# A change to a kernel

A Trainium2 kernel in raw Bass. Each change is traced through the code before it is run; then its result is given, and at the end why.

## The inputs

The reference program's inputs, by name, type and shape:

~~~text
x: float32 [8, 512, 256]
ctx_1024: float32 [8, 1024, 256]
mask_BxSxS2_bk0: bool [8, 512, 1024]
L0_xattn_w_q: float32 [256, 256]
L0_xattn_w_k: float32 [256, 256]
L0_xattn_w_v: float32 [256, 256]
L0_xattn_w_o: float32 [256, 256]
L0_ffn_w_router: float32 [256]
L0_ffn_W_qkv: float32 [768, 256]
L0_ffn_W_out: float32 [256, 256]
L0_ffn_g1: float32 [256]
L0_ffn_g2: float32 [256]
L0_ffn_W1: float32 [682, 256]
L0_ffn_W2: float32 [682, 256]
L0_ffn_W3: float32 [256, 682]
~~~

## The kernel

This version passes the check below. Parts that the changes do not touch are left out, as marked.

~~~python
from contextlib import ExitStack
import concourse.bass as bass
from concourse import mybir
P = 128
B = 8
S = 512
SK = 1024
D = 256
H = 16
HD = D // H
HV = HD + 1
KC = D // P
QT = S // P
# ... lines 14 to 20 left out
N_PAIR = 3
CAP = 128
DFF = 682
FT = 6
# ... lines 25 to 31 left out
I32 = mybir.dt.int32
ALU = mybir.AluOpType
ACT = mybir.ActivationFunctionType
# ... lines 35 to 60 stand in the diff
             ("P", "xT0", 15, False), ("P", "xT1", 17, False), ("P", "V2", 18, False), ("P", "Q0", 19, False),
             ("P", "V3", 21, False), ("P", "Q1", 23, False)]
ACT_SLOT_0 = [("I", "K10", 2), ("I", "K11", 4), ("P", "K00", 8), ("P", "K01", 9), ("P", "K10", 10), ("P", "K11", 11),
# ... lines 64 to 84 stand in the diff
        sb = lambda name, shape, dt=F32: top.enter_context(nc.sbuf_tensor(name, shape, dt))
        sem = lambda name: top.enter_context(nc.semaphore(name))
        pair_bank = [top.enter_context(nc.psum_tensor(f"pair_bank{i}", [P, 2, 512], F32)) for i in range(N_PAIR)]
        o_bank = top.enter_context(nc.psum_tensor("o_bank", [P, 512], F32))
        m_bank = top.enter_context(nc.psum_tensor("m_bank", [P, 512], F32))
        bank = [pair_bank[i // 2][:, i % 2] for i in range(2 * N_PAIR)] + [o_bank[:], m_bank[:]]
# ... lines 91 to 93 left out
        before = sb("before", [P, QT, S], BF16)
        block_of = sb("block_of", [P, H8])
        parity = sb("parity", [P, 2])
        causal = sb("causal", [P, CAP])
        neg_half = sb("neg_half", [P, QT])
        wq, wk, wv = (sb(n, [P, KC, D]) for n in ("wq_sb", "wk_sb", "wv_sb"))
        wo = sb("wo", [P, KC, D])
        wqkv = sb("wqkv", [P, KC, 3 * D])
        wout = sb("wout", [P, KC, D])
        w1, w2 = (sb(n, [P, KC, FT * P]) for n in ("w1", "w2"))
# ... lines 104 to 114 left out
        probs = [sb(f"probs{i}", [P, HG, S]) for i in range(2)]
# ... lines 116 to 119 left out
        xn_t = sb("xn_t", [P, KC, S])
        o_blk = sb("o_blk", [P, S])
        o_nrm = sb("o_nrm", [P, S])
# ... lines 123 to 131 stand in the diff
        score, rank = sb("score", [P, QT]), sb("rank", [P, QT, 2])
# ... lines 133 to 139 stand in the diff
        ms = sb("ms", [P, 4])
        hid = sb("hid", [P, D])
        hid_t = sb("hid_t", [P, KC, CAP])
        hid2_t = sb("hid2_t", [P, KC, CAP])
# ... lines 144 to 151 left out
        att = sb("att", [P, D])
# ... lines 153 to 158 left out
        flags_i = sb("flags_i", [1, 1], I32)
        w_in = {n: sem(f"{n}_in") for n in ("wk", "wv", "wq", "ffn_w", "rows")}
        before_set, spare_done = sem("before_set"), sem("spare_done")
        consts, w_zero, w_perm, valid_ready, valid_t = (
            sem("consts"), sem("w_zero"), sem("w_perm"), sem("valid_ready"), sem("valid_t"))
        ctx_ready, ctx_free, x_ready, x_free = sem("ctx_ready"), sem("ctx_free"), sem("x_ready"), sem("x_free")
        mask_ready, mask_free, differ_ready = sem("mask_ready"), sem("mask_free"), sem("differ_ready")
        var_ready, rstd_ready, xn_ready, xT_sb = sem("var_ready"), sem("rstd_ready"), sem("xn_ready"), sem("xT_sb")
# ... lines 167 to 185 stand in the diff
            sp.sem_inc(ctx_free, -1)
            sp.dma_start(ctx_in[:], io["ctxT"][b].rearrange("(c p) k -> p c k", p=P)).then_inc(ctx_ready, 16)
        def load_x(sp, b):
# ... lines 189 to 191 left out
        def load_residual(sp, b):
            sp.wait_ge(x1_free, 1)
            sp.sem_inc(x1_free, -1)
            sp.dma_start(x1[:], io["x"][b].rearrange("(t p) d -> p t d", p=P)).then_inc(xres_in, 16)
        def load_mask(sp, b):
            sp.wait_ge(mask_free, 1)
# ... lines 198 to 212 stand in the diff
            return last
        strips = [slice(j, j + 32) for j in range(0, P, 32)]
        def product(dst, pairs, begins=True, ends=True):
            for n, (a, c) in enumerate(pairs):
                for j in strips:
                    last = nc.tensor.matmul(dst[j], a[:, j], c, start=(begins and n == 0),
                                            stop=(ends and n == len(pairs) - 1))
            return last
        def share(part, n):
            return range(n) if part is None else range(part * n // 2, (part + 1) * n // 2)
# ... lines 223 to 226 left out
        def take_bank(pe, i):
            pe.wait_ge(bank_free[i], 1)
            pe.sem_inc(bank_free[i], -1)
            return bank[i]
        def pe_project(pe, stage, i, part=None):
            if stage[0] == "K":
# ... lines 233 to 239 left out
                if part != 0:
                    last.then_inc(done["K"], 1)
            elif stage[0] == "V":
                n = int(stage[1])
                dst = take_bank(pe, i)
                for e in range(2):
                    t = 2 * n + e
                    last = product(dst[:, e * D:(e + 1) * D],
                                   [(ctx_in[:, c, t * P:(t + 1) * P], wv[:, c, :]) for c in range(KC)])
                last.then_inc(done["V"], 1)
            elif stage[0:2] == "xT":
# ... lines 251 to 253 left out
                    pe.sem_inc(xn_ready, -1)
                dst = take_bank(pe, i)
                transposes(dst, [xn[:, t, c * P:(c + 1) * P] for t in range(QT)]).then_inc(done["xT"], 1)
            elif stage[0] == "Q":
                m = int(stage[1])
                if m == 0:
                    pe.wait_ge(xT_sb, 2)
                    pe.sem_inc(xT_sb, -2)
                dst = take_bank(pe, i)
                product(dst, [(wq[:, c, m * P:(m + 1) * P], xn_t[:, c]) for c in range(KC)]).then_inc(done["Q"], 1)
        def pe_ffn(pe, stage, i, part=None):
            if stage in ("wo0", "wo1"):
                pr = int(stage[2])
                if pr == 0:
                    pe.wait_ge(o_t_ready, 2)
                    pe.sem_inc(o_t_ready, -2)
                dst = take_bank(pe, i)
                for e in range(2):
                    t = 2 * pr + e
                    last = product(dst[:, e * D:(e + 1) * D], [(o_t[:, m, t * P:(t + 1) * P], wo[:, m]) for m in range(M2)])
                last.then_inc(done["wo"], 1)
            elif stage == "spread":
                pe.wait_ge(score_ready, 1)
                pe.sem_inc(score_ready, -1)
                dst = take_bank(pe, i)
                transposes(dst, [score[:, t:t + 1].broadcast_to([P, P]) for t in range(QT)]).then_inc(done["spread"], 1)
            elif stage == "gather":
# ... lines 281 to 290 stand in the diff
                dst = take_bank(pe, i)
                transposes(dst, [hid[:, c * P:(c + 1) * P] for c in range(KC)]).then_inc(done["hidT"], 1)
            elif stage == "kq":
                pe.wait_ge(hidT_sb, 1)
                pe.sem_inc(hidT_sb, -1)
                dst = take_bank(pe, i)
                for n, first in enumerate((D, D + P, 0, P)):
                    last = product(dst[:, n * CAP:(n + 1) * CAP],
                                   [(wqkv[:, c, first:first + P], hid_t[:, c]) for c in range(KC)])
                last.then_inc(done["kq"], 1)
            elif stage == "v":
                dst = take_bank(pe, i)
                product(dst[:, 0:D], [(hid_t[:, c], wqkv[:, c, 2 * D:3 * D]) for c in range(KC)]).then_inc(done["v"], 1)
            elif stage == "pv":
# ... lines 305 to 315 left out
                last.then_inc(done["pv"], 1)
            elif stage == "wout":
# ... lines 318 to 320 left out
                product(dst[:, 0:D], [(os_t[:, m], wout[:, m]) for m in range(M2)]).then_inc(done["wout"], 1)
            elif stage == "hid2T":
# ... lines 323 to 325 left out
                transposes(dst, [x_res[:, c * P:(c + 1) * P] for c in range(KC)]).then_inc(done["hid2T"], 1)
            elif stage in ("u0", "u1", "w0", "w1"):
# ... lines 328 to 332 left out
                dst = take_bank(pe, i)
                for f in range(3):
                    last = product(dst[:, f * P:(f + 1) * P],
                                   [(w[:, c, (3 * r + f) * P:(3 * r + f + 1) * P], hid2_t[:, c]) for c in range(KC)])
                last.then_inc(done[stage[0]], 1)
            elif stage == "down":
                pe.wait_ge(gate_ready, 2 if part is None else 1)
                pe.sem_inc(gate_ready, -2 if part is None else -1)
                dst = bank[i] if part == 1 else take_bank(pe, i)
# ... lines 342 to 359 stand in the diff
                pe.sem_inc(checks_ready, -1)
                nc.tensor.matmul(bank[i][0:1, 0:3], ones_col[:], checks[:], start=True, stop=True).then_inc(done["flag"], 1)
# ... lines 362 to 367 left out
        def ring(b, s, e, after=0):
# ... lines 369 to 423 left out
        def act_project(act, stage, b, i):
            if stage[0] == "K":
                m, half = int(stage[1]), int(stage[2])
                act.wait_ge(done["K"], 1)
                act.sem_inc(done["K"], -1)
                nc.scalar.activation(k_sb[b % 2][:, m, half * 512:(half + 1) * 512], bank[i], ACT.Copy
                                     ).then_inc(bank_free[i], 1)
                act.drain().then_inc(k_sb_ready, 1)
            elif stage[0:2] == "xT":
                c = int(stage[2])
                act.wait_ge(done["xT"], 1)
                act.sem_inc(done["xT"], -1)
                nc.scalar.activation(xn_t[:, c], bank[i], ACT.Copy).then_inc(bank_free[i], 1)
                act.drain().then_inc(xT_sb, 1)
            elif stage == "differ":
# ... lines 439 to 442 left out
        def act_ffn(act, stage, i):
            if stage == "spread":
                act.wait_ge(done["spread"], 1)
# ... lines 446 to 456 stand in the diff
                nc.scalar.activation(hid_t[:], bank[i][:, 0:D].rearrange("p (c k) -> p c k", c=KC), ACT.Copy
                                     ).then_inc(bank_free[i], 1)
                act.drain().then_inc(hidT_sb, 1)
            elif stage == "v":
                act.wait_ge(done["v"], 1)
                act.sem_inc(done["v"], -1)
                nc.scalar.activation(by_head(v_s[:])[:, :, 0:HD], bank[i][:, 0:D].rearrange("p (h d) -> p h d", h=H), ACT.Copy
                                     ).then_inc(bank_free[i], 1)
                act.drain().then_inc(v_s_ready, 1)
            elif stage == "hid2T":
                act.wait_ge(done["hid2T"], 1)
                act.sem_inc(done["hid2T"], -1)
                nc.scalar.activation(hid2_t[:], bank[i][:, 0:D].rearrange("p (c k) -> p c k", c=KC), ACT.Copy
                                     ).then_inc(bank_free[i], 1)
                act.drain().then_inc(hid2T_sb, 1)
            elif stage in ("u0", "u1"):
# ... lines 473 to 477 left out
                nc.scalar.activation(half_tanh[r][:], bank[i][:, 0:3 * P], ACT.Tanh, scale=0.5).then_inc(tanh_ready, 1)
# ... lines 479 to 501 left out
        def dve_project(dve, stage, b, i, ok, general=False):
# ... lines 503 to 522 left out
            elif stage[0] == "V":
                n = int(stage[1])
                dve.wait_ge(done["V"], 1)
                dve.sem_inc(done["V"], -1)
# ... lines 527 to 534 left out
                last.then_inc(bank_free[i], 1)
# ... lines 536 to 538 left out
            elif stage[0] == "Q":
                m = int(stage[1])
                dve.wait_ge(done["Q"], 1)
                dve.sem_inc(done["Q"], -1)
                for par in range(2):
                    last = nc.vector.tensor_scalar(q_sb[b % 2][:, m, par], bank[i], parity[:, par:par + 1], None, ALU.mult)
                last.then_inc(bank_free[i], 1)
                dve.drain().then_inc(q_sb_ready, 1)
        def square_sum(dve, src, col):
            nc.vector.scalar_tensor_tensor(out=squares[:], in0=src, scalar=1.0, in1=src, op0=ALU.mult, op1=ALU.mult,
                                           accum_out=ms[:, col:col + 1])
# ... lines 550 to 556 stand in the diff
                    dve.wait_ge(xres_in, 16)
                    dve.sem_inc(xres_in, -16)
                dve.wait_ge(done["wo"], 1)
                dve.sem_inc(done["wo"], -1)
                nc.vector.tensor_tensor(x1[:, 2 * pr:2 * pr + 2], x1[:, 2 * pr:2 * pr + 2],
                                        bank[i].rearrange("p (t d) -> p t d", t=2), ALU.add).then_inc(bank_free[i], 1)
                dve.drain()
                for t in (2 * pr, 2 * pr + 1):
                    nc.vector.bn_stats(stats2[:, t], x1[:, t])
# ... lines 566 to 570 left out
            elif stage == "y":
# ... lines 572 to 580 left out
                dve.drain().then_inc(score_ready, 1)
            elif stage in ("rank0", "rank1", "rank2", "rank3"):
                t = int(stage[4])
                if t == 0:
                    dve.wait_ge(all_ready, 1)
                    dve.sem_inc(all_ready, -1)
# ... lines 587 to 595 left out
                if t == QT - 1:
                    dve.drain()
                    select(t)
                    dve.drain().then_inc(sel_ready, 1)
# ... lines 600 to 615 stand in the diff
                nc.vector.tensor_copy(k_f[:], bank[i][:, 0:D].rearrange("p (m k) -> p m k", m=M2))
                for par in range(2):
                    last = nc.vector.tensor_scalar(q_f[:, :, par], bank[i][:, D:2 * D].rearrange("p (m k) -> p m k", m=M2),
                                                   parity[:, par:par + 1], None, ALU.mult)
                last.then_inc(bank_free[i], 1)
                dve.drain().then_inc(kq_sb, 1)
            elif stage == "pv":
                dve.wait_ge(done["pv"], 1)
                dve.sem_inc(done["pv"], -1)
                nc.vector.transpose(o_blk[:], bank[i]).then_inc(bank_free[i], 1)
# ... lines 626 to 636 left out
            elif stage == "wout":
                dve.wait_ge(done["wout"], 1)
                dve.sem_inc(done["wout"], -1)
# ... lines 640 to 642 left out
                nc.vector.tensor_copy(att[:], bank[i][:, 0:D]).then_inc(bank_free[i], 1)
# ... lines 644 to 647 left out
            elif stage in ("u0", "u1"):
# ... lines 649 to 651 left out
                nc.vector.scalar_tensor_tensor(out=silu2[r][:], in0=half_tanh[r][:], scalar=1.0, in1=bank[i][:, 0:3 * P],
                                               op0=ALU.add, op1=ALU.mult).then_inc(bank_free[i], 1)
                dve.drain().then_inc(tanh_free, 1)
            elif stage in ("w0", "w1"):
# ... lines 656 to 658 left out
                nc.vector.scalar_tensor_tensor(out=gate[:, 3 * r:3 * r + 3].rearrange("p f k -> p (f k)"), in0=bank[i][:, 0:3 * P],
                                               scalar=0.5, in1=silu2[r][:], op0=ALU.mult, op1=ALU.mult
                                               ).then_inc(bank_free[i], 1)
                dve.drain().then_inc(gate_ready, 1)
            elif stage == "check":
                nc.vector.tensor_scalar(ties[0][:, 0:B * S // 32], inv_f[:].rearrange("p b c -> p (b c)"), DEN_LOW, None,
                                        ALU.is_ge)
                dve.drain()
                nc.vector.scalar_tensor_tensor(out=ties[0][:, 0:B * S // 32], in0=inv_f[:].rearrange("p b c -> p (b c)"),
                                               scalar=DEN_HIGH, in1=ties[0][:, 0:B * S // 32], op0=ALU.is_le, op1=ALU.mult,
                                               accum_out=checks[:, 2:3])
                dve.drain().then_inc(checks_ready, 1)
            elif stage == "down":
                dve.wait_ge(done["down"], 1)
# ... lines 673 to 689 stand in the diff
                pool.sem_inc(var_ready, -1)
                nc.gpsimd.tensor_scalar(veps[:], mv[:, :, 1], LN_EPS, None, ALU.add)
                pool.drain()
                nc.gpsimd.tensor_tensor(rstd[:], veps[:], neg_half[:], ALU.pow).then_inc(rstd_ready, 1)
            elif stage == "differ":
                pool.wait_ge(mask_ready, 32)
                pool.sem_inc(mask_ready, -32)
                first = mask_row[:].bitcast(I32)
                for t in range(QT):
                    last = nc.gpsimd.tensor_tensor(mask_words[:, t * WORDS:(t + 1) * WORDS], mask_words[:, t * WORDS:(t + 1) * WORDS],
                                                   first, ALU.subtract)
                last.then_inc(differ_ready, 1)
        def pool_ffn(pool, stage):
            if stage == "var":
                pool.wait_ge(var2_ready, 1)
                pool.sem_inc(var2_ready, -1)
                nc.gpsimd.tensor_scalar(veps2[:], mv2[:, :, 1], LN_EPS, None, ALU.add)
                pool.drain()
                nc.gpsimd.tensor_tensor(rstd2[:], veps2[:], neg_half[:], ALU.pow).then_inc(rstd2_ready, 1)
            elif stage == "causal":
                for e in range(2):
                    pool.wait_ge(pf_ready, 1)
                    pool.sem_inc(pf_ready, -1)
                    half = p_f[:, 2 * e:2 * e + 2].rearrange("p r m a k -> p (r m a) k")
# ... lines 714 to 719 stand in the diff
                pool.sem_inc(ms_ready, -1)
                nc.gpsimd.tensor_scalar(ms[:, col + 1:col + 2], ms[:, col:col + 1], 1.0 / D, RMS_EPS, ALU.mult, ALU.add)
                pool.drain()
                nc.gpsimd.tensor_tensor(ms[:, col:col + 1], ms[:, col + 1:col + 2], neg_half[:, 0:1], ALU.pow
                                        ).then_inc(rms_ready, 1)
        def slots(b, table):
            has = {"A": b > 0, "F": b > 0, "N": True, "P": b < B - 1, "I": True}
            return [e[1:] + (e[0],) for e in table if has[e[0]]]
        with ExitStack() as ctx:
# ... lines 729 to 735 left out
            def _(sp):
# ... lines 737 to 753 left out
                sp.dma_start(wo[:], io["woT"].rearrange("(c p) n -> p c n", p=P)).then_inc(w_in["ffn_w"], 16)
                sp.dma_start(wqkv[:], io["wqkvT"].rearrange("(c p) n -> p c n", p=P)).then_inc(w_in["ffn_w"], 16)
                sp.dma_start(wout[:], io["woutT"].rearrange("(c p) n -> p c n", p=P)).then_inc(w_in["ffn_w"], 16)
                sp.dma_start(w1[:, :, 0:DFF], io["w1T"].rearrange("(c p) n -> p c n", p=P)).then_inc(w_in["ffn_w"], 16)
# ... lines 758 to 764 left out
                for b in range(B):
                    if b + 2 < B:
# ... lines 767 to 781 stand in the diff
                nc.gpsimd.memset(before[:], 1.0).then_inc(before_set, 1)
                nc.gpsimd.memset(ident[:], 0.0)
                nc.gpsimd.memset(neg_half[:], -0.5)
                nc.gpsimd.memset(causal[:], 0.0)
# ... lines 786 to 790 left out
                nc.gpsimd.affine_select(out=ident[:], in_=ident[:], compare_op=ALU.not_equal, fill=1.0, base=0,
                                        pattern=[[-1, P]], channel_multiplier=1)
                nc.gpsimd.affine_select(out=block_of[:], in_=block_of[:], compare_op=ALU.is_ge, fill=0.0,
                                        base=0, pattern=[[-HD, H8]], channel_multiplier=1)
                pool.drain()
                nc.gpsimd.affine_select(out=block_of[:], in_=block_of[:], compare_op=ALU.is_gt, fill=0.0,
                                        base=HD, pattern=[[HD, H8]], channel_multiplier=-1)
                pool.drain().then_inc(consts, 1)
                pool_project(pool, "var")
                nc.gpsimd.memset(w1[:, :, DFF:], 0.0)
                nc.gpsimd.memset(w2[:, :, DFF:], 0.0)
                nc.gpsimd.memset(w3[:, DFF // P], 0.0)
# ... lines 803 to 808 stand in the diff
                for t in range(QT):
                    nc.gpsimd.affine_select(out=before[:, t], in_=before[:, t], compare_op=ALU.is_gt, fill=0.0,
                                            base=t * P, pattern=[[-1, S]], channel_multiplier=1)
                nc.gpsimd.affine_select(out=causal[:], in_=causal[:], compare_op=ALU.is_ge, fill=-1e30,
                                        base=0, pattern=[[-1, CAP]], channel_multiplier=1)
                pool.drain().then_inc(consts, 1)
                pool_project(pool, "differ")
                for b in range(B):
                    for stage, kind in slots(b, POOL_ORDER):
                        if kind == "F":
                            pool_ffn(pool, stage)
                        else:
                            pool_project(pool, stage)
                for stage in POOL_FFN:
                    pool_ffn(pool, stage)
            @block.scalar
            def _(act):
                for n, (w, s) in enumerate(((wk, "wk"), (wq, "wq"))):
                    act.wait_ge(w_in[s], 16)
                    for c in range(KC):
                        nc.scalar.activation(w[:, c].rearrange("p (m h d) -> p m h d", m=M2, h=H8),
                                             w_perm_in[n][:, c].rearrange("p (m d h) -> p m h d", m=M2, h=H8), ACT.Copy)
                    act.drain().then_inc(w_perm, 1)
                for stage in ("K00", "xT0", "xT1", "K01"):
                    act_project(act, stage, 0, BANK_FIRST[stage])
                for b in range(B):
# ... lines 835 to 845 left out
                for stage in ACT_FFN:
                    if stage == "fs":
                        act_ffn_scores(act, B - 1, STEPS - 1)
                    else:
                        act_ffn(act, stage, BANK_LAST[stage])
            @block.vector
            def _(dve):
                for s in bank_free:
                    dve.sem_inc(s, 1)
                for s in s_free:
                    dve.sem_inc(s, 1)
# ... lines 857 to 863 stand in the diff
                dve_project(dve, "xn", 0, MISC, None)
                dve_project(dve, "Q0", 0, BANK_FIRST["Q0"], None)
                dve.wait_ge(w_in["rows"], 16 * B)
                nc.vector.tensor_scalar(rows[:], rows_u8[:], -1.0, 1.0, ALU.mult, ALU.add).then_inc(valid_ready, 1)
                dve.wait_ge(valid_t, 1)
                nc.vector.tensor_copy(valid[:].rearrange("p b t -> p (b t)"), bank[BANK_FIRST["valid"]][:, 0:B * KT]
                                      ).then_inc(bank_free[BANK_FIRST["valid"]], 1)
# ... lines 871 to 888 left out
                for stage in ("wo0", "wo1", "y"):
                    dve_ffn(dve, stage, B - 1, BANK_LAST.get(stage, MISC))
# ... lines 891 to 894 left out
                                               in1=ties[0][:], op0=ALU.is_le, op1=ALU.mult, accum_out=checks[:, 0:1])
                dve.wait_ge(mask_free, 1)
# ... lines 897 to 903 stand in the diff
                nc.vector.tensor_scalar(flags[0:1, 0:1], bank[BANK_LAST["flag"]][0:1, 0:1], float(P * B * G * S // 32), None,
                                        ALU.not_equal)
                nc.vector.tensor_scalar(flags[0:1, 1:2], bank[BANK_LAST["flag"]][0:1, 1:2], 0.0, None, ALU.is_gt)
                nc.vector.tensor_scalar(flags[0:1, 2:3], bank[BANK_LAST["flag"]][0:1, 2:3], float(P * B * S // 32), None,
# ... lines 908 to 912 left out
            def _(pe):
                def stage_part(name):
                    return name.split(":")[0], MISC, int(name.split(":")[1]) if ":" in name else None
                def valid_keys():
# ... lines 917 to 920 left out
                    nc.tensor.transpose(dst[:, 0:B * KT], rows[:], ident[0:B * KT, 0:B * KT]).then_inc(valid_t, 1)
# ... lines 922 to 932 left out
                for i in range(2 * N_PAIR):
                    pe.wait_ge(bank_free[i], 1)
# ... lines 935 to 961 left out
                for stage in PE_FFN:
# ... lines 963 to 968 left out
                    else:
                        name, _, part = stage_part(stage)
                        pe_ffn(pe, name, BANK_LAST[name], part)
        with ExitStack() as ctx:
# ... lines 973 to 983 left out
            sc = va[1][:].rearrange("p t n -> p (t n)")[:, 0:H * CAP].rearrange("p (h k) -> p h k", h=H)
# ... lines 985 to 992 left out
            def pe_ffn_max(pe, stage, i):
# ... lines 994 to 1001 left out
                if stage[0:2] == "sc":
                    m, e = n // 2, n % 2
                    nc.tensor.matmul(dst, q_f[:, m, 0], k_block[:, m, 4 * e:4 * e + 4, :], start=True, stop=True
                                     ).then_inc(done["sc"], 1)
                else:
                    transposes(dst, [sc[:, h] for h in range(4 * n, 4 * n + 4)]).then_inc(done["pT"], 1)
            def act_ffn_max(act, stage, i):
                if stage in ("exp0", "exp1"):
# ... lines 1010 to 1013 left out
                    nc.scalar.activation(sc[:, half], sc[:, half], ACT.Exp, scale=HD ** -0.5).then_inc(pr_ready, 1)
                else:
                    n = int(stage[2])
                    act.wait_ge(done["pT"], 1)
                    act.sem_inc(done["pT"], -1)
                    nc.scalar.activation(p_f[:, 2 * (n % 2):2 * (n % 2) + 2, n // 2],
                                         bank[i].rearrange("p (r a k) -> p r a k", r=2, a=2), ACT.Copy
                                         ).then_inc(bank_free[i], 1)
# ... lines 1022 to 1024 left out
            def dve_ffn_max(dve, stage, i):
                if stage == "kq":
                    dve.wait_ge(done["kq"], 1)
                    dve.sem_inc(done["kq"], -1)
# ... lines 1029 to 1032 left out
                    nc.vector.tensor_copy(q_f[:, :, 0], bank[i][:, D:2 * D].rearrange("p (m k) -> p m k", m=M2)
                                          ).then_inc(bank_free[i], 1)
                    dve.drain().then_inc(kq_sb, 1)
                elif stage[0:2] == "sc":
                    n = int(stage[2])
                    dve.wait_ge(done["sc"], 1)
                    dve.sem_inc(done["sc"], -1)
                    nc.vector.tensor_tensor(sc[:, 4 * n:4 * n + 4], bank[i].rearrange("p (h k) -> p h k", h=4),
                                            causal[:].unsqueeze(1).broadcast_to([P, 4, CAP]), ALU.add
                                            ).then_inc(bank_free[i], 1)
# ... lines 1043 to 1051 left out
            def _(sp):
                general = sp.value_load(flags_i[0:1, 0:1], min_val=0, max_val=1)
                with sp.If(general == 1):
                    with sp.Fori(0, B) as b:
                        load_x(sp, b)
                        load_ctx(sp, b)
# ... lines 1058 to 1064 stand in the diff
                with pool.If(general == 1):
                    with pool.Fori(0, B) as b:
                        pool_project(pool, "var")
                        for stage in POOL_FFN_MAX:
                            pool_ffn(pool, stage)
            @block.scalar
            def _(act):
                general = act.value_load(flags_i[0:1, 0:1], min_val=0, max_val=1)
                with act.If(general == 1):
                    with act.Fori(0, B) as b:
                        for stage in ("K00", "K01", "K10", "K11", "xT0", "xT1"):
                            act_project(act, stage, 0, MISC)
# ... lines 1077 to 1082 left out
                        for stage in ACT_FFN_MAX:
                            if stage[0:2] in ("ex", "pT"):
                                act_ffn_max(act, stage, MISC)
                            else:
                                act_ffn(act, stage, MISC)
            @block.vector
            def _(dve):
                general = dve.value_load(flags_i[0:1, 0:1], min_val=0, max_val=1)
# ... lines 1091 to 1096 stand in the diff
                        dve.sem_inc(m_read[i], 1)
                    with dve.Fori(0, B) as b:
                        dve_project(dve, "stats", 0, MISC, None)
# ... lines 1100 to 1103 left out
                        nc.vector.tensor_reduce(masked[:], mask_bf, op=ALU.add, axis=AX.X)
# ... lines 1105 to 1123 left out
                        nc.vector.tensor_copy(neg_rows[0:H, :], bank[MISC][0:H, :]).then_inc(bank_free[MISC], 1)
                        dve.drain().then_inc(neg_rows_set, 1)
                        for g in range(G):
                            dve.drain()
# ... lines 1128 to 1134 stand in the diff
                        dve.drain()
            @block.tensor
            def _(pe):
                general = pe.value_load(flags_i[0:1, 0:1], min_val=0, max_val=1)
                with pe.If(general == 1):
                    pe.wait_ge(lower_set, 1)
                    pe.sem_inc(lower_set, -1)
                    with pe.Fori(0, B) as b:
# ... lines 1143 to 1236 left out
~~~

## The check

Each version is built for the chip and then run in the instruction-level simulator with its race detector on. The run must end, and the outputs must be finite and agree with the reference within bounds. A version can fail by a data race, a semaphore race, a deadlock, NaN or inf, wrong values, a read of memory that it has not written, or a refusal by the build. The simulator fills memory that was never written with NaN and refuses most reads of bytes that still belong to an earlier tile.

## Change 1, to the kernel above

~~~diff
--- before.py
+++ after.py
@@ -35,26 +35,24 @@
 AX = mybir.AxisListType
 MISC = 7
 BANK_FIRST = {"xT0": 0, "xT1": 1, "K00": 2, "Q0": 3, "K01": 4, "valid": MISC}
-BANK_LAST = {"wo0": 0, "wo1": 1, "spread": 7, "gather": 0, "selT": 1, "hidT": 7, "kq": 0, "v": 1, "pv": 7, "wout": 0,
-             "hid2T": 1, "flag": 6, "u0": 7, "w0": 0, "u1": 1, "w1": 2, "down": 3, "scat1": 4, "scat0": 5}
+BANK_LAST = {"wo0": 0, "wo1": 1, "spread": 7, "gather": 0, "hidT": 7, "kq": 0, "v": 1, "pv": 7, "wout": 0,
+             "hid2T": 1, "flag": 6, "u0": 7, "w0": 0, "u1": 1, "w1": 2, "down": 3}
 FS_STEP = 16
 PE_SLOT = [("P", "K00", 0, False), ("P", "K01", 1, False), ("F", "wo0", 2, False), ("F", "wo1", 3, False),
            ("P", "V0", 4, True), ("P", "K10", 5, False), ("F", "spread", 6, False), ("P", "K11:0", 7, False), ("P", "K11:1", 8, False),
-           ("P", "xT0", 9, False), ("P", "xT1", 10, False), ("F", "gather", 11, False), ("F", "selT", 12, False),
+           ("P", "xT0", 9, False), ("P", "xT1", 10, False), ("F", "gather", 11, False), ("P", "V1", 12, False),
            ("F", "hidT", 13, False), ("F", "kq", 14, False), ("F", "v", 15, False),
-           ("F", "fs", FS_STEP, False), ("P", "Q0", 16, False), ("P", "V1", 17, False), ("P", "V2", 18, False),
-           ("F", "pv", 19, False), ("P", "Q1", 20, False), ("F", "wout", 21, False), ("P", "V3", 22, False),
-           ("F", "hid2T", 23, False),
+           ("F", "fs", FS_STEP, False), ("P", "Q0:0", 17, False), ("P", "Q0:1", 18, False), ("F", "pv", 19, False),
+           ("P", "V2", 20, False), ("F", "wout", 21, False), ("P", "V3", 22, False), ("F", "hid2T", 23, False),
            ("F", "u0", 24, False), ("F", "w0", 25, False), ("F", "u1", 26, False), ("F", "w1", 27, False),
-           ("F", "down:0", 28, False), ("F", "down:1", 29, False), ("F", "scat1", 30, False), ("F", "scat0", 31, False)]
+           ("F", "down:0", 28, False), ("F", "down:1", 29, False), ("P", "Q1:0", 30, False), ("P", "Q1:1", 31, False)]
 ACT_SLOT = [("P", "K00", 0), ("P", "K01", 1), ("P", "K10", 5), ("F", "spread", 6), ("P", "K11", 8), ("P", "xT0", 9),
-            ("P", "xT1", 10), ("F", "selT", 12), ("F", "hidT", 13), ("F", "v", 15), ("F", "fs", FS_STEP), ("P", "differ", 21),
+            ("P", "xT1", 10), ("F", "hidT", 13), ("F", "v", 15), ("F", "fs", FS_STEP), ("P", "differ", 21),
             ("F", "hid2T", 23), ("F", "u0", 24), ("F", "u1", 26)]
 DVE_ORDER = [("A", "norm3"), ("F", "wo0"), ("F", "wo1"), ("P", "V0"), ("F", "y"), ("P", "stats"), ("P", "xn"), ("F", "rank0"),
-             ("N", "norm0"), ("F", "rank1"), ("F", "rank2"), ("F", "rank3"), ("F", "gather"), ("F", "base"),
-             ("F", "kq"), ("N", "norm1"), ("P", "Q0"), ("P", "V1"), ("P", "V2"), ("F", "pv"), ("P", "Q1"), ("F", "wout"),
-             ("P", "V3"), ("N", "norm2"), ("F", "u0"), ("F", "w0"), ("F", "u1"), ("F", "w1"), ("F", "down"), ("F", "scat1"),
-             ("F", "scat0")]
+             ("N", "norm0"), ("F", "rank1"), ("F", "rank2"), ("F", "rank3"), ("F", "gather"), ("P", "V1"), ("F", "base"),
+             ("F", "kq"), ("N", "norm1"), ("P", "Q0"), ("F", "pv"), ("P", "V2"), ("F", "wout"), ("P", "V3"),
+             ("N", "norm2"), ("F", "u0"), ("F", "w0"), ("F", "u1"), ("F", "w1"), ("F", "down"), ("P", "Q1")]
 PE_SLOT_0 = [("I", "valid", 0, False), ("I", "V0", 0, False), ("I", "V1", 1, False), ("I", "K10", 2, False),
              ("I", "V2", 3, False), ("I", "K11", 4, False), ("I", "V3", 5, False), ("I", "Q1", 6, False), ("P", "K00", 8, False), ("P", "K01", 9, False),
              ("P", "K10", 10, False), ("P", "K11", 11, False), ("P", "V0", 12, False), ("P", "V1", 13, False),
@@ -64,21 +62,21 @@
               ("P", "xT0", 15), ("P", "xT1", 17), ("P", "differ", 20)]
 DVE_ORDER_0 = [("I", "V0"), ("I", "V1"), ("I", "V2"), ("I", "V3"), ("I", "Q1"), ("P", "stats"), ("N", "norm0"), ("P", "xn"), ("P", "V0"),
                ("P", "V1"), ("N", "norm1"), ("P", "V2"), ("P", "Q0"), ("P", "V3"), ("P", "Q1"), ("N", "norm2")]
-POOL_ORDER = [("F", "var"), ("P", "var"), ("F", "rms0"), ("F", "causal"), ("F", "rms1"), ("P", "differ")]
-PE_FFN = ["wo0", "wo1", "spread", "gather", "selT", "hidT", "kq", "v", "fs", "pv", "wout", "hid2T", "flag", "u0", "w0", "u1",
-          "w1", "down:0", "down:1", "scat1", "scat0"]
-ACT_FFN = ["spread", "selT", "hidT", "v", "fs", "hid2T", "u0", "u1"]
-DVE_FFN = ["wo0", "wo1", "y", "rank0", "rank1", "rank2", "rank3", "gather", "kq", "base", "pv", "wout", "check", "u0", "w0", "u1", "w1",
-           "down", "scat1", "scat0"]
-POOL_FFN = ["var", "rms0", "causal", "rms1"]
+POOL_ORDER = [("F", "var"), ("P", "var"), ("F", "rms0"), ("F", "causal"), ("F", "rms1"), ("P", "differ"), ("F", "add")]
+PE_FFN = ["wo0", "wo1", "spread", "gather", "hidT", "kq", "v", "fs", "pv", "wout", "hid2T", "flag", "u0", "w0", "u1",
+          "w1", "down:0", "down:1"]
+ACT_FFN = ["spread", "hidT", "v", "fs", "hid2T", "u0", "u1"]
+DVE_FFN = ["wo0", "wo1", "y", "rank0", "rank1", "rank2", "rank3", "gather", "base", "kq", "pv", "wout", "check", "u0", "w0", "u1", "w1",
+           "down"]
+POOL_FFN = ["var", "rms0", "causal", "rms1", "add"]
 SPARE = {"wo0": 12, "spread": 24, "gather": 36, "hidT": 10, "pv": 14, "wout": 6, "hid2T": 10}
 SPARE_FIRST = 18
 SPARE_Q0 = 10
-PE_FFN_MAX = ["wo0", "wo1", "spread", "gather", "selT", "hidT", "kq", "v", "sc0", "sc1", "sc2", "sc3", "pT0", "pT1", "pT2", "pT3",
-              "pv", "wout", "hid2T", "u0", "w0", "u1", "w1", "down", "scat1", "scat0"]
-ACT_FFN_MAX = ["spread", "selT", "hidT", "v", "exp0", "exp1", "pT0", "pT1", "pT2", "pT3", "hid2T", "u0", "u1"]
+PE_FFN_MAX = ["wo0", "wo1", "spread", "gather", "hidT", "kq", "v", "sc0", "sc1", "sc2", "sc3", "pT0", "pT1", "pT2", "pT3",
+              "pv", "wout", "hid2T", "u0", "w0", "u1", "w1", "down"]
+ACT_FFN_MAX = ["spread", "hidT", "v", "exp0", "exp1", "pT0", "pT1", "pT2", "pT3", "hid2T", "u0", "u1"]
 DVE_FFN_MAX = ["wo0", "wo1", "y", "rank0", "rank1", "rank2", "rank3", "gather", "base", "kq", "sc0", "sc1", "soft0", "sc2", "sc3", "soft1",
-               "pv", "wout", "u0", "w0", "u1", "w1", "down", "scat1", "scat0"]
+               "pv", "wout", "u0", "w0", "u1", "w1", "down"]
 POOL_FFN_MAX = ["var", "rms0", "rms1"]
 def program(nc, io, out):
     with ExitStack() as top:
@@ -123,9 +121,11 @@
         o_t = sb("o_t", [P, KC, S])
         inv_all = sb("inv_all", [P, B * G, S // 32])
         x1 = sb("x1", [P, QT, D])
-        y = sb("y", [P, QT, D])
+        y_tok = sb("y_tok", [P, QT, D + 1])
+        y = y_tok[:, :, 0:D]
+        row_of = sb("row_of", [P, 1], I32)
+        first_row = sb("first_row", [P, 1])
         base = sb("base", [P, QT, D])
-        out_sb = sb("out_sb", [P, QT, D])
         stats2 = sb("stats2", [P, QT, 6])
         mv2 = sb("mv2", [P, QT, 2])
         veps2, rstd2 = sb("veps2", [P, QT]), sb("rstd2", [P, QT])
@@ -133,7 +133,6 @@
         all_scores = sb("all_scores", [P, S])
         ties = [sb(f"ties{i}", [P, S]) for i in range(2)]
         sel = sb("sel", [P, QT, CAP])
-        sel_t = sb("sel_t", [P, S])
         x_sel = sb("x_sel", [P, D])
         x_res = sb("x_res", [P, D])
         squares = sb("squares", [P, D])
@@ -167,19 +166,19 @@
         k_sb_ready, v_sb_ready, q_sb_ready = sem("k_sb_ready"), sem("v_sb_ready"), sem("q_sb_ready")
         bank_free = [sem(f"bank_free{i}") for i in range(8)]
         done = {n: sem(f"{n}_done") for n in (
-            "K", "V", "xT", "Q", "wo", "spread", "gather", "selT", "hidT", "kq", "v", "sc", "pT", "pv", "wout", "hid2T", "u",
-            "w", "down", "scat", "flag")}
+            "K", "V", "xT", "Q", "wo", "spread", "gather", "hidT", "kq", "v", "sc", "pT", "pv", "wout", "hid2T", "u",
+            "w", "down", "flag")}
         s_ready, s_free = [sem(f"s_ready{i}") for i in range(N_PAIR)], [sem(f"s_free{i}") for i in range(N_PAIR)]
         o_ready, o_free, o_t_ready = sem("o_ready"), sem("o_free"), sem("o_t_ready")
         xres_in, x1_free = sem("xres_in"), sem("x1_free")
         var2_ready, rstd2_ready = sem("var2_ready"), sem("rstd2_ready")
-        score_ready, all_ready, sel_ready, selT_sb = sem("score_ready"), sem("all_ready"), sem("sel_ready"), sem("selT_sb")
+        score_ready, all_ready, sel_ready, added = sem("score_ready"), sem("all_ready"), sem("sel_ready"), sem("added")
         ms_ready, rms_ready, hid_ready, hidT_sb = sem("ms_ready"), sem("rms_ready"), sem("hid_ready"), sem("hidT_sb")
         v_s_ready, kq_sb, pf_ready, pf_causal = sem("v_s_ready"), sem("kq_sb"), sem("pf_ready"), sem("pf_causal")
         os_ready, hid2_ready, hid2T_sb = sem("os_ready"), sem("hid2_ready"), sem("hid2T_sb")
         tanh_ready, tanh_free, gate_ready, delta_ready = (
             sem("tanh_ready"), sem("tanh_free"), sem("gate_ready"), sem("delta_ready"))
-        out_ready, out_stored, checks_ready = sem("out_ready"), sem("out_stored"), sem("checks_ready")
+        base_ready, base_stored, checks_ready = sem("base_ready"), sem("base_stored"), sem("checks_ready")
         by_head = lambda t: t[:, 0:H * HV].rearrange("p (h c) -> p h c", c=HV)
         def load_ctx(sp, b):
             sp.wait_ge(ctx_free, 1)
@@ -198,15 +197,9 @@
             sp.sem_inc(mask_free, -1)
             sp.dma_start(mask_in[:], io["mask"][b].rearrange("(t p) k -> p t k", p=P)).then_inc(mask_ready, 16)
         def store(sp, b):
-            sp.wait_ge(out_ready, 1)
-            sp.sem_inc(out_ready, -1)
-            sp.dma_start(out[b].rearrange("(t p) d -> p t d", p=P), out_sb[:]).then_inc(out_stored, 16)
-        def store_last(sp, b):
-            for pr in (1, 0):
-                sp.wait_ge(out_ready, 1)
-                sp.sem_inc(out_ready, -1)
-                sp.dma_start(out[b].rearrange("(t p) d -> p t d", p=P)[:, 2 * pr:2 * pr + 2], out_sb[:, 2 * pr:2 * pr + 2]
-                             ).then_inc(out_stored, 16)
+            sp.wait_ge(base_ready, 1)
+            sp.sem_inc(base_ready, -1)
+            sp.dma_start(out[b].rearrange("(t p) d -> p t d", p=P), base[:]).then_inc(base_stored, 16)
         def transposes(dst, srcs):
             for n, src in enumerate(srcs):
                 last = nc.tensor.transpose(dst[:, n * P:(n + 1) * P], src, ident[:])
@@ -281,10 +274,7 @@
                 pe.wait_ge(sel_ready, 1)
                 pe.sem_inc(sel_ready, -1)
                 dst = take_bank(pe, i)
-                product(dst[:, 0:D], [(sel[:, t], y[:, t]) for t in range(QT)]).then_inc(done["gather"], 1)
-            elif stage == "selT":
-                dst = take_bank(pe, i)
-                transposes(dst, [sel[:, t] for t in range(QT)]).then_inc(done["selT"], 1)
+                product(dst[:, 0:D + 1], [(sel[:, t], y_tok[:, t]) for t in range(QT)]).then_inc(done["gather"], 1)
             elif stage == "hidT":
                 pe.wait_ge(hid_ready, 1)
                 pe.sem_inc(hid_ready, -1)
@@ -342,18 +332,6 @@
                 last = product(dst[:, 0:D], [(gate[:, f], w3[:, f]) for f in share(part, FT)], part != 1, part != 0)
                 if part != 0:
                     last.then_inc(done["down"], 1)
-            elif stage in ("scat1", "scat0"):
-                pr = int(stage[4])
-                if pr == 1:
-                    pe.wait_ge(delta_ready, 1)
-                    pe.sem_inc(delta_ready, -1)
-                    pe.wait_ge(selT_sb, 1)
-                    pe.sem_inc(selT_sb, -1)
-                dst = take_bank(pe, i)
-                for e in range(2):
-                    t = 2 * pr + e
-                    last = product(dst[:, e * D:(e + 1) * D], [(sel_t[:, t * P:(t + 1) * P], att[:])])
-                last.then_inc(done["scat"], 1)
             elif stage == "flag":
                 pe.wait_ge(o_free, 1)
                 pe.wait_ge(checks_ready, 1)
@@ -446,11 +424,6 @@
                 act.sem_inc(done["spread"], -1)
                 nc.scalar.activation(all_scores[:], bank[i], ACT.Copy).then_inc(bank_free[i], 1)
                 act.drain().then_inc(all_ready, 1)
-            elif stage == "selT":
-                act.wait_ge(done["selT"], 1)
-                act.sem_inc(done["selT"], -1)
-                nc.scalar.activation(sel_t[:], bank[i], ACT.Copy).then_inc(bank_free[i], 1)
-                act.drain().then_inc(selT_sb, 1)
             elif stage == "hidT":
                 act.wait_ge(done["hidT"], 1)
                 act.sem_inc(done["hidT"], -1)
@@ -550,7 +523,7 @@
             dve.drain().then_inc(ms_ready, 1)
         def select(t):
             nc.vector.tensor_scalar(sel[:, t], iota_r[:], rank[:, t, 0:1], rank[:, t, 1:2], ALU.subtract, ALU.is_equal)
-        def dve_ffn(dve, stage, b, i, halves=False):
+        def dve_ffn(dve, stage, b, i):
             if stage in ("wo0", "wo1"):
                 pr = int(stage[2])
                 if pr == 0:
@@ -600,16 +573,22 @@
             elif stage == "gather":
                 dve.wait_ge(done["gather"], 1)
                 dve.sem_inc(done["gather"], -1)
-                nc.vector.tensor_copy(x_sel[:], bank[i][:, 0:D]).then_inc(bank_free[i], 1)
+                nc.vector.tensor_copy(x_sel[:], bank[i][:, 0:D])
                 dve.drain()
                 square_sum(dve, x_sel[:], 0)
+                dve.wait_ge(added, 16)
+                dve.sem_inc(added, -16)
+                nc.vector.tensor_scalar(row_of[:], bank[i][:, D:D + 1], first_row[:], None, ALU.add).then_inc(bank_free[i], 1)
+                dve.drain()
+                nc.vector.tensor_scalar(first_row[:], first_row[:], float(S), None, ALU.add)
                 dve.wait_ge(rms_ready, 1)
                 dve.sem_inc(rms_ready, -1)
                 nc.vector.scalar_tensor_tensor(out=hid[:], in0=x_sel[:], scalar=ms[:, 0:1], in1=g1_b[:],
                                                op0=ALU.mult, op1=ALU.mult).then_inc(hid_ready, 1)
             elif stage == "base":
-                nc.vector.tensor_tensor(base[:], x1[:], y[:], ALU.add)
+                nc.vector.tensor_tensor(base[:], x1[:], y, ALU.add)
                 dve.drain().then_inc(x1_free, 1)
+                dve.drain().then_inc(base_ready, 1)
             elif stage == "kq":
                 dve.wait_ge(done["kq"], 1)
                 dve.sem_inc(done["kq"], -1)
@@ -673,17 +652,6 @@
                 dve.sem_inc(done["down"], -1)
                 nc.vector.tensor_tensor(att[:], att[:], bank[i][:, 0:D], ALU.add).then_inc(bank_free[i], 1)
                 dve.drain().then_inc(delta_ready, 1)
-            elif stage in ("scat1", "scat0"):
-                pr = int(stage[4])
-                if pr == 1:
-                    dve.wait_ge(out_stored, 16)
-                    dve.sem_inc(out_stored, -16)
-                dve.wait_ge(done["scat"], 1)
-                dve.sem_inc(done["scat"], -1)
-                nc.vector.tensor_tensor(out_sb[:, 2 * pr:2 * pr + 2], base[:, 2 * pr:2 * pr + 2],
-                                        bank[i].rearrange("p (t d) -> p t d", t=2), ALU.add).then_inc(bank_free[i], 1)
-                if pr == 0 or halves:
-                    dve.drain().then_inc(out_ready, 1)
         def pool_project(pool, stage):
             if stage == "var":
                 pool.wait_ge(var_ready, 1)
@@ -714,6 +682,13 @@
                     last = nc.gpsimd.affine_select(out=half, in_=half, compare_op=ALU.is_ge, fill=0.0, base=0,
                                                    pattern=[[0, H8], [1, CAP]], channel_multiplier=-1)
                 last.then_inc(pf_causal, 1)
+            elif stage == "add":
+                pool.wait_ge(delta_ready, 1)
+                pool.sem_inc(delta_ready, -1)
+                pool.wait_ge(base_stored, 16)
+                pool.sem_inc(base_stored, -16)
+                nc.gpsimd.indirect_dma_start(out.rearrange("b s d -> (b s) d"), bass.IndirectOffsetOnAxis(row_of[:, 0:1], 0),
+                                             att[:], None, compute_op=ALU.add).then_inc(added, 16)
             elif stage in ("rms0", "rms1"):
                 col = 2 * int(stage[3])
                 pool.wait_ge(ms_ready, 1)
@@ -767,15 +742,13 @@
                         load_x(sp, b + 2)
                     if b > 0:
                         load_residual(sp, b)
+                        store(sp, b - 1)
                     if b + 1 < B:
                         load_mask_and_row(b + 1)
                     if b + 2 < B:
                         load_ctx(sp, b + 2)
-                    if b > 0:
-                        store(sp, b - 1)
-                store_last(sp, B - 1)
-                sp.wait_ge(out_stored, 32)
-                sp.sem_inc(out_stored, -16)
+                store(sp, B - 1)
+                sp.wait_ge(added, 16)
             N_FFN_W = 10
             @block.gpsimd
             def _(pool):
@@ -803,6 +776,8 @@
                 pool.drain().then_inc(w_zero, 1)
                 nc.gpsimd.memset(va[1][:, :, H * HV:], 1.0)
                 nc.gpsimd.memset(v_s[:], 1.0)
+                nc.gpsimd.iota(y_tok[:, :, D], pattern=[[P, QT]], base=0, channel_multiplier=1,
+                               allow_small_or_imprecise_dtypes=True)
                 nc.gpsimd.iota(iota_r[:], pattern=[[1, CAP]], base=0, channel_multiplier=0,
                                allow_small_or_imprecise_dtypes=True)
                 pool.wait_ge(spare_done, 1)
@@ -857,7 +832,8 @@
                 for s in (ctx_free, x_free, mask_free, o_free, x1_free):
                     dve.sem_inc(s, 1)
                 dve.sem_inc(tanh_free, 2)
-                dve.sem_inc(out_stored, 16)
+                dve.sem_inc(added, 16)
+                nc.vector.memset(first_row[:], 0.0)
                 dve_project(dve, "stats", 0, MISC, None)
                 dve.wait_ge(consts, 1)
                 nc.vector.tensor_reduce(parity[:], block_of[:].rearrange("p (h a) -> p a h", a=2), op=ALU.add, axis=AX.X)
@@ -897,7 +873,7 @@
                 nc.vector.tensor_reduce(checks[:, 1:2], differs[:], op=ALU.add, axis=AX.X)
                 dve.drain()
                 for stage in DVE_FFN[3:]:
-                    dve_ffn(dve, stage, B - 1, BANK_LAST.get(stage, MISC), halves=True)
+                    dve_ffn(dve, stage, B - 1, BANK_LAST.get(stage, MISC))
                     dve.drain()
                 dve.wait_ge(done["flag"], 1)
                 dve.sem_inc(done["flag"], -1)
@@ -1058,7 +1034,7 @@
                         load_mask(sp, b)
                         load_residual(sp, b)
                         store(sp, b)
-                    sp.wait_ge(out_stored, 16)
+                    sp.wait_ge(added, 16)
             @block.gpsimd
             def _(pool):
                 general = pool.value_load(flags_i[0:1, 0:1], min_val=0, max_val=1)
@@ -1091,6 +1067,7 @@
                 with dve.If(general == 1):
                     nc.vector.tensor_scalar(lower[:], ident[:], -BIG, None, ALU.mult)
                     nc.vector.memset(neg_rows, 0.0)
+                    nc.vector.memset(first_row[:], 0.0)
                     dve.drain().then_inc(lower_set, 1)
                     for i in range(2):
                         dve.sem_inc(g_read[i], 1)
@@ -1128,7 +1105,7 @@
                             dve_norm(dve, 0, g)
                         for stage in DVE_FFN_MAX:
                             dve.drain()
-                            if stage[0:2] in ("kq", "sc", "so") and stage[0:4] != "scat":
+                            if stage[0:2] in ("kq", "sc", "so"):
                                 dve_ffn_max(dve, stage, MISC)
                             else:
                                 dve_ffn(dve, stage, 0, MISC)
~~~

### Trace

1. The hunks, in order.
 - Tables: the `selT`, `scat1`, `scat0` stages go. `Q0` and `Q1` in `PE_SLOT` become `Q0:0`, `Q0:1`, `Q1:0`, `Q1:1`. `V1`, `V2`, `Q1` move. `POOL_ORDER` and `POOL_FFN` gain `add`, while `POOL_FFN_MAX` stays `["var", "rms0", "rms1"]`.
 - Buffers: `y` becomes a view of `y_tok` [P, 4, 257]; `row_of` (I32) and `first_row` are new; `out_sb` and `sel_t` go.
 - Semaphores: `selT_sb`, `out_ready`, `out_stored` and two `done` entries go; `added`, `base_ready`, `base_stored` come.
 - `store`: writes `base` to `out[b]`; `store_last` goes.
 - PE: `gather` is 257 columns wide; `selT` and `scat` go.
 - ACT: `selT` goes.
 - DVE: `gather` also makes `row_of`; `base` signals the store; `scat` goes.
 - Pool: `add` is an accumulating indirect DMA from `att` into `out`.
 - SP: `store(b - 1)` moves ahead of the mask and context loads; the last wait is on `added`.
 - Start-up: an `iota` into `y_tok[:, :, D]`, a memset of `first_row`, `added` raised by 16. The general path resets `first_row` and waits on `added`.

2. Space. `out_sb` (4096 bytes per partition) and `sel_t` (2048) leave; `y_tok` adds 16 and the two small tensors 4 each before padding. The footprint falls, so no sum is needed.

3. Row numbers. `iota(y_tok[:, :, D], pattern=[[P, QT]], base=0, channel_multiplier=1)` writes p + 128t. Tokens are laid out `(t p) d`, so this is the token number. `gather` multiplies one-hot `sel` by `y_tok[:, t]`: 257 fp32 columns fit a 512-column bank. Then `row_of = bank[i][:, D:D + 1] + first_row`. For batches 0, 3 and 7, `first_row` is 0, 1536 and 3584, raised by `float(S)` after each read with a drain between. These match rows of `(b s) d` and are exact in fp32.

4. Is column D written before PE reads it? The iota comes before that of `iota_r` on the same engine, and both precede `pool.drain().then_inc(consts, 1)`. DVE reads `iota_r` in `select`, and PE's `gather` waits on `sel_ready` from that. DVE's exact wait for the second `consts` is in lines left out. DVE's `y` stage fills columns 0:D only, so it does not overwrite the column.

5. Are the operands legal? `row_of` has one PSUM tensor input and an SBUF [P, 1] scalar, which the Trainium skill's VectorE page allows. The accumulating DMA is issued from GpSimd, and the skill's DMA page ties accumulation to that queue. That page also warns that indices must be unique within one DMA. Each `sel` column is a distinct rank, so the indices are distinct provided that ranks are; the lines that build rank are left out.

6. Can the add and the stores meet in DRAM? Store(b) increments `base_stored` by 16 and Pool waits `base_stored` 16 before add(b). Store(b+1) waits `base_ready`, raised by DVE's `base`, which follows `gather` of b+1, which waited `added` 16 from add(b). So the accesses form a chain: store(b), add(b), store(b+1). The skill's rule of waiting for an earlier DMA's full count before an accumulate is met.

7. Reuse of `att`, `row_of` and `base`. The next `row_of` write, the next `att` write (in `wout`) and the next `base` write all follow `dve.wait_ge(added, 16)`. `added` runs 16 (start), 0 at the first gather, 16 after the first add, and so on. SP's final `wait_ge(added, 16)` follows `store(sp, B - 1)`, whose `base_ready` comes after the last gather's decrement, so the stale 16 cannot satisfy it.

8. SP order. In iteration b, `load_residual(sp, b)` waits `x1_free` from the same `base` stage that next raises `base_ready`. Moving `store(b - 1)` ahead therefore adds no wait beyond one already made. The bank of `gather` is released once, now by the `row_of` instruction, the last reader. Nothing fails here.

9. The new split `Q0:0`, `Q0:1`. `stage_part` turns these into ("Q0", MISC, 0) and ("Q0", MISC, 1). `K` honours a part with `if part != 0: last.then_inc(done["K"], 1)`, and `down` with `dst = bank[i] if part == 1 else take_bank(pe, i)`. Does `Q`? Its branch is printed whole:
 `if m == 0: pe.wait_ge(xT_sb, 2); pe.sem_inc(xT_sb, -2)`, then `dst = take_bank(pe, i)` and `product(dst, [...]).then_inc(done["Q"], 1)`.
 There is no reference to `part`, and no hunk touches this branch. Each half therefore does the whole stage, waits included.

10. Count `xT_sb` through slot 1, the first to take the F entries of `PE_SLOT`. In slot 0, which has no F work, the table is presumably `PE_SLOT_0`, whose `Q0` is unsplit; the choosing lines are left out. Initial projection: ACT's xT0 and xT1 raise it to 2, and `Q0` takes 2. Slot 0: again +2, −2, leaving 0. Slot 1: PE positions 9 and 10 issue xT0 and xT1, ACT raises `xT_sb` to 2, `Q0:0` at position 17 takes it to 0 and raises `done["Q"]` to 1. `Q0:1` at position 18 then waits `xT_sb >= 2`. The only printed increments are ACT's `act.drain().then_inc(xT_sb, 1)`, one per xT stage, each after a wait on `done["xT"]`. The next xT products stand on PE's queue in slot 2, behind `Q0:1`. PE waits on itself.

11. Does anything else release it? DVE's `Q0` takes `done["Q"]` once and frees the bank, then goes on to `pv`, which needs PE position 19. ACT reaches `hid2T`, which needs position 23. Neither raises `xT_sb`. The slot loop in lines 935 to 961 is left out, but it is unchanged, and the printed callee has no behaviour for half a `Q`. Even past the wait, `Q1:0` and `Q1:1` would each take MISC and each raise `done["Q"]`, against one DVE consumer.

12. General path. `POOL_FFN_MAX` has no `add`, and the Pool block there is printed whole. The first gather takes the leftover `added` from 16 to 0; the second waits 16 with nobody to raise it. That is another hang, met only if the flag is 1, and later than step 10.

13. Weighing. The scatter rewrite holds in its synchronisation as printed. The split of `Q0` lacks its implementation: in slot 1 PE needs two further `xT_sb` increments that only its own later instructions can cause. That holds on every schedule and comes before the general path's missing `add`. The forecast is a deadlock at `Q0:1`; what remains uncertain is the left-out slot loop and a possible build refusal of a new instruction.

Verdict before the run: it deadlocks (chance of passing: 4 in 100).

### Result

The version deadlocked.

~~~text
DeadlockException: Deadlock detected!
simulate(): machine quiescent with 5 timeline(s) still parked — deadlock:
  Core 0: PE waits for ACT, ACT waits for PE.
  The program has branches, so an instruction said to be still to come may never run.
  Core 0: PE is stuck at I-5979 (EventSemaphore, just before kernel.py:211): xT_sb (Sem122) is 0 and must be >= 2. ACT I-1142 (Drain, just before kernel.py:400) would add 1, but comes 121 instructions after I-964, where ACT is stuck; 11 more instructions would add to it.
  Core 0: ACT is stuck at I-964 (EventSemaphore, just before kernel.py:400): s_ready2 (Sem155) is 0 and must be >= 1. PE I-5997 (Matmult, kernel.py:375) would add 1, but comes 15 instructions after I-5979, where PE is stuck; 141 more instructions would add to it.
  Core 0: PL is stuck at I-283 (EventSemaphore, just before kernel.py:696): ms_ready (Sem170) is 0 and must be >= 1. DVE I-2960 (Drain, just before kernel.py:622) would add 1, but comes 19 instructions after I-2939, where DVE is stuck; 16 more instructions would add to it.
  Core 0: DVE is stuck at I-2939 (EventSemaphore, just before kernel.py:604): pv_done (Sem146) is 0 and must be >= 1. PE I-6028 (Matmult, kernel.py:304) would add 1, but comes 42 instructions after I-5979, where PE is stuck; 8 more instructions would add to it.
  Core 0: SP is stuck at I-114 (EventSemaphore, just before kernel.py:198): mask_free (Sem117) is 0 and must be >= 1. ACT I-984 (Drain, just before kernel.py:400) would add 1, but comes 14 instructions after I-964, where ACT is stuck; 7 more instructions would add to it.
~~~

## Trying a fix

Steps 9 and 10 found this fault: PE I-5979 holds at `xT_sb` 0 of 2 because `Q0:1` repeats the whole stage. The `Q` branch must honour `part`: one wait, one bank, one `done["Q"]`. Step 12's missing `add` is mended too.

~~~diff
--- before.py
+++ after.py
@@ -78,5 +78,5 @@
 DVE_FFN_MAX = ["wo0", "wo1", "y", "rank0", "rank1", "rank2", "rank3", "gather", "base", "kq", "sc0", "sc1", "soft0", "sc2", "sc3", "soft1",
                "pv", "wout", "u0", "w0", "u1", "w1", "down"]
-POOL_FFN_MAX = ["var", "rms0", "rms1"]
+POOL_FFN_MAX = ["var", "rms0", "rms1", "add"]
 def program(nc, io, out):
     with ExitStack() as top:
@@ -250,9 +250,11 @@
             elif stage[0] == "Q":
                 m = int(stage[1])
-                if m == 0:
+                if m == 0 and part != 1:
                     pe.wait_ge(xT_sb, 2)
                     pe.sem_inc(xT_sb, -2)
-                dst = take_bank(pe, i)
-                product(dst, [(wq[:, c, m * P:(m + 1) * P], xn_t[:, c]) for c in range(KC)]).then_inc(done["Q"], 1)
+                dst = bank[i] if part == 1 else take_bank(pe, i)
+                last = product(dst, [(wq[:, c, m * P:(m + 1) * P], xn_t[:, c]) for c in share(part, KC)], part != 1, part != 0)
+                if part != 0:
+                    last.then_inc(done["Q"], 1)
         def pe_ffn(pe, stage, i, part=None):
             if stage in ("wo0", "wo1"):
~~~

With `KC` = 2, `share` gives each half one product. The first starts the sums in the bank and the second adds to them, with one bank take and one `done["Q"]` per stage, and one `xT_sb` wait for `Q0`. In the general path each gather now finds the preceding `add`'s 16. The risk is the left-out slot loop, should another stage use `MISC` between the halves, and the accumulating indirect DMA, which the deadlocked run may never have reached. Chance of passing: 83 in 100.

The patched version stopped with an error in the simulator.

~~~text
RuntimeError: Attempt to update semaphore #169 added but it's being used by a software dma
~~~

### A second try, on top of the first

The deadlock no longer shows; the run now stops at another fault that it hid. The message says that semaphore 169, `added`, was updated while a software DMA uses it; it names no instruction. Pool's `indirect_dma_start` raises `added` through `.then_inc(added, 16)`, and DMAs issued from GpSimd are the software kind. The change also made DVE update it: `dve.sem_inc(added, 16)` at start-up and `dve.sem_inc(added, -16)` in `gather`. The likely trigger is that decrement, once a DMA has used the semaphore. A repair must leave `added` to the DMAs alone: Pool waits a growing count, then hands DVE a separate semaphore. A static count needs Pool's general loop unrolled, and both SP waits need totals, 16 times 8 and 32 times 8.

~~~diff
--- before.py
+++ after.py
@@ -180,4 +180,5 @@
             sem("tanh_ready"), sem("tanh_free"), sem("gate_ready"), sem("delta_ready"))
         base_ready, base_stored, checks_ready = sem("base_ready"), sem("base_stored"), sem("checks_ready")
+        add_done, adds = sem("add_done"), []
         by_head = lambda t: t[:, 0:H * HV].rearrange("p (h c) -> p h c", c=HV)
         def load_ctx(sp, b):
@@ -579,6 +580,6 @@
                 dve.drain()
                 square_sum(dve, x_sel[:], 0)
-                dve.wait_ge(added, 16)
-                dve.sem_inc(added, -16)
+                dve.wait_ge(add_done, 1)
+                dve.sem_inc(add_done, -1)
                 nc.vector.tensor_scalar(row_of[:], bank[i][:, D:D + 1], first_row[:], None, ALU.add).then_inc(bank_free[i], 1)
                 dve.drain()
@@ -692,4 +693,7 @@
                 nc.gpsimd.indirect_dma_start(out.rearrange("b s d -> (b s) d"), bass.IndirectOffsetOnAxis(row_of[:, 0:1], 0),
                                              att[:], None, compute_op=ALU.add).then_inc(added, 16)
+                adds.append(stage)
+                pool.wait_ge(added, 16 * len(adds))
+                pool.sem_inc(add_done, 1)
             elif stage in ("rms0", "rms1"):
                 col = 2 * int(stage[3])
@@ -751,5 +755,5 @@
                         load_ctx(sp, b + 2)
                 store(sp, B - 1)
-                sp.wait_ge(added, 16)
+                sp.wait_ge(added, 16 * B)
             N_FFN_W = 10
             @block.gpsimd
@@ -835,5 +839,5 @@
                     dve.sem_inc(s, 1)
                 dve.sem_inc(tanh_free, 2)
-                dve.sem_inc(added, 16)
+                dve.sem_inc(add_done, 1)
                 nc.vector.memset(first_row[:], 0.0)
                 dve_project(dve, "stats", 0, MISC, None)
@@ -1037,10 +1041,10 @@
                         load_residual(sp, b)
                         store(sp, b)
-                    sp.wait_ge(added, 16)
+                    sp.wait_ge(added, 32 * B)
             @block.gpsimd
             def _(pool):
                 general = pool.value_load(flags_i[0:1, 0:1], min_val=0, max_val=1)
                 with pool.If(general == 1):
-                    with pool.Fori(0, B) as b:
+                    for b in range(B):
                         pool_project(pool, "var")
                         for stage in POOL_FFN_MAX:
~~~

Only the DMAs now raise `added`: 128 after the main path and 256 after the general one. Pool's wait passes once its own add has landed, and `add_done` alternates between 1 and 0 as `added` was meant to do, so the reuse of `att`, `row_of` and `base` stays ordered. The risks are the unrolled Pool loop, one more semaphore, and a fault that the stop hid, in the add's values or its indirect form. Chance of passing: 77 in 100.

The patched version passed the check.

The pass confirms the two halves of `Q0` and `Q1` together with `added` left to the DMAs; the patched version was not run on a chip. Both faults are cured. Pool gives up overlap: it now waits at `add` until its DMA has landed. The `add` in `POOL_FFN_MAX` and the unrolled Pool loop were not tested alone, and no message shows whether the check took the general path. Which update of `added` stopped the second run stays open; the decrement was only called likely.

## Why change 1 failed

For the deadlock the rule comes from the code: what a stage takes must be produced for it by instructions that do not themselves stand behind its wait. The same `Q` branch was safe in the kernel before the change because `Q0` and `Q1` stood unsplit in the table. On a chip the wait could not be met either; the Trainium skill's page on hangs names unsatisfiable semaphore waits.

For the second fault the rule is that, once a software DMA has used a semaphore and as long as the simulator takes it as "being used by a software dma", it is updated by software DMAs alone, as the adds share `added` in the patch: other instructions may wait on it, but credits and decrements go on a semaphore of their own. The simulator enforces it, and the Trainium skill's DMA page says to dedicate one semaphore. Before the change there was no `added`; the output was stored from the SP queue and signalled through `out_stored`.

The trace in hindsight. Steps 9 and 10 decided the deadlock: the unread `part`, then two takes of 2 against a count of 2.

Step 11 is false at "ACT reaches `hid2T`": ACT stopped at I-964, waiting for `s_ready2` to be 1, before any `hid2T`.

Step 13 is false where it says that the scatter rewrite "holds in its synchronisation as printed". The counts of step 7 balance, but DVE's updates put `added`, the semaphore of a software DMA, to a use that the simulator refuses. Step 5 tied the accumulating DMA to GpSimd and did not ask who else updates its semaphore.

Step 10's choice of `PE_SLOT_0` for slot 0 and step 11's slot loop rested on left-out lines; the increments still to come in the first message fit slot 1.

Step 12's fault, the missing `add` in `POOL_FFN_MAX`, was mended before any run could show it. The order of step 6 passed the race detector in the patched version, with `add_done` in place of DVE's use of `added`.

To carry over. When a schedule table splits a stage into `:0` and `:1`, check that the stage's branch reads `part`: decrements that over both halves add up to the unsplit stage's, with waits to match, one bank taken, one completion, and a share of the products in each half. When a semaphore counts a software DMA, check that nothing but software DMAs updates it: wait for a growing count and, where a credit must be given or taken, use a separate semaphore.
